# A change to a kernel

A Trainium2 kernel in raw Bass. Each change is traced through the code before it is run; then its result is given, and at the end why.

## The inputs

From the reference program:

~~~python
kernel_name = 'mk_adaln_d1_jaxref_r8_4522d5'
~~~

The reference program's inputs, by name, type and shape:

~~~text
L0_attn_x: float32 [4, 512, 128]
L0_attn_Wq: float32 [128, 128]
L0_attn_bq: float32 [128]
L0_attn_Wk: float32 [128, 128]
L0_attn_bk: float32 [128]
L0_attn_Wv: float32 [128, 128]
L0_attn_bv: float32 [128]
L0_attn_Wo: float32 [128, 128]
L0_attn_bo: float32 [128]
L0_attn_gamma: float32 [128]
L0_attn_beta: float32 [128]
L0_ffn_gate_w: float32 [128, 8]
L0_ffn_gate_b: float32 [8]
L0_ffn_w1: float32 [8, 128, 512]
L0_ffn_b1: float32 [8, 512]
L0_ffn_w2: float32 [8, 512, 128]
L0_ffn_b2: float32 [8, 128]
L0_ffn_ln_g: float32 [128]
L0_ffn_ln_b: float32 [128]
L0_c: float32 [4, 128]
L0_wmod: float32 [128, 768]
~~~

## The kernel

This version passes the check below. Parts that the changes do not touch are left out, as marked.

~~~python
from contextlib import ExitStack
import concourse.bass as bass
from concourse import mybir
F32 = mybir.dt.float32
F32R = mybir.dt.float32r
ALU = mybir.AluOpType
ACT = mybir.ActivationFunctionType
AX = mybir.AxisListType
P = 128
EPS = 1e-5
TEMP = 0.9
LOWEST = -3.0e38
def ds(i, n=1):
    return bass.ds(i, n)
def build(nc, x, wq, bq, wk, bk, wv, bv, wo, bo, gamma, beta, gate_w, gate_b, w1, b1, w2, b2,
          ln_g, ln_b, c, wmod, out):
    B, T, C = x.shape
    H, DH = 16, C // 16
    E, _, F = w1.shape
    TT = T // P
    NT = B * TT
    QUADS = H // 4
    FC = F // P
    N = B * T
    assert C == P and T == 512 and DH == 8 and FC == 4
    SCALE = float(DH) ** -0.5
    ROW_BQ, ROW_BK, ROW_C, NROWS = E * FC, E * FC + 1, E * FC + 2, E * FC + 2 + B
    Q_PIECE, K_PIECE = (0, 0, 1), (0, 1, 0)
    MAX_ROW = 3 * DH
    Q_ROWS = MAX_ROW + 2
    K_ROWS = P // 4
    ONE = 1
    FILLS = [[(0, 3, 0)], [(1, 3, 0)], [(0, 2, 0), (0, 0, 384)], [(1, 2, 0), (1, 0, 384)],
             [(2, 3, 0)], [(3, 3, 0)], [(2, 2, 0), (2, 0, 384)], [(3, 2, 0), (3, 0, 384)],
             [(0, 1, 0), (2, 1, 256)], [(1, 1, 0), (3, 1, 256)]]
    NFILL = len(FILLS)
    AFTER = []
    for f in range(NFILL):
        AFTER.append((AFTER[-1] if AFTER else 0) + len(FILLS[f]))
    NMAX = AFTER[-1]
    DURING = [((QUADS - 1) * NFILL * (n + 1) + QUADS * NFILL - 1) // (QUADS * NFILL) for n in range(QUADS * NFILL)]
    UNITS = [[(0, 0, 0), (1, 0, 512)], [(2, 0, 0), (3, 0, 512)],
# ... lines 43 to 45 left out
    NU = len(UNITS)
    PLACE = {(h, ch): u * 1024 + col for u, parts in enumerate(UNITS) for h, ch, col in parts}
    PV_ORDER = [(0, 1), (1, 3), (3, 3), (2, 4)]
    q_rows = nc.dram_tensor("q_rows", [B, H, Q_ROWS, T], F32)
    k_rows = nc.dram_tensor("k_rows", [B, H, K_ROWS, T], F32)
    gates_dram = nc.dram_tensor("gates_dram", [E, N], F32)
    x_v = x.rearrange("b (t p) c -> p (b t) c", p=P)
    out_v = out.rearrange("b (t p) c -> p (b t) c", p=P)
    w1_v = w1.rearrange("e d f -> d e f")
    w2_v = w2.rearrange("e (k f) d -> f e k d", f=P)
    def row(v):
        return v.rearrange("(o n) -> o n", o=1).to_broadcast([P, v.shape[0]])
    with ExitStack() as whole:
        def sem(name):
            return whole.enter_context(nc.semaphore(name))
        def shared(name, shape, dt=F32):
            return whole.enter_context(nc.sbuf_tensor(name, shape, dt))
        xs = shared("xs", [P, NT, C])
        ident = shared("ident", [P, P])
        cols = shared("cols", [P, NROWS])
        half_neg = shared("half_neg", [P, NT])
        gate_out = shared("gate_out", [P, B, C])
# ... lines 68 to 70 left out
        logits = shared("logits", [P, NT, E])
        gate_b_all = shared("gate_b_all", [P, E])
        w1_raw = shared("w1_raw", [P, 2, F])
        w2_raw = shared("w2_raw", [P, 2, FC, C])
        b2_rows = shared("b2_rows", [E, C])
        w_in = sem("w_in")
        go = sem("go")
        def wait_apart(eng, sem_, value):
            if not isinstance(value, int):
                value = eng.to_reg(value)
                eng.wait_ge(go, 1)
            eng.wait_ge(sem_, value)
        with ExitStack() as ctx:
            def sb(name, shape, dt=F32):
                return ctx.enter_context(nc.sbuf_tensor(name, shape, dt))
            def ps(name, shape):
                return ctx.enter_context(nc.psum_tensor(name, shape, F32))
# ... lines 88 to 100 left out
            stats = sb("stats", [P, TT, 6])
            mv = sb("mv", [P, TT, 2])
            vare = sb("vare", [P, TT])
            rstd = sb("rstd", [P, TT])
# ... lines 105 to 126 left out
            S = ps("S", [P, 2, 1024])
            X = ps("X", [P, 2, 512])
            O = ps("O", [P, 512])
            M = ps("M", [P, 512])
            KV = S[:, 1, :].rearrange("p (n c) -> p n c", n=2)
            FIRST_BANKS = 4
            def fill_bank(b, q, f):
                n = (NFILL * q + f) % FIRST_BANKS
                if isinstance(b, int) and b == 0 and n >= 2:
                    return S[:, 0, (n - 2) * 512:(n - 1) * 512]
                return X[:, f % 2, :]
# ... lines 138 to 161 left out
                def load_x(b):
                    if b > 0:
                        sp.wait_ge(x_in, ONE + 16 * b)
                    sp.dma_start(xs[:, TT * b:TT * (b + 1), :], x_v[:, TT * b:TT * (b + 1), :]).then_inc(x_in, 16)
# ... lines 166 to 179 left out
                def save(b):
                    for done, src, dst, piece in ((q_lo, q_out, q_rows, Q_PIECE), (k_lo, k_out, k_rows, K_PIECE)):
                        sp.wait_ge(done, ONE + b + 1)
                        for r, half in enumerate(piece):
                            sp.dma_start(dst[b, :, DH * r:DH * (r + 1), :], src[:, half, :].bitcast(F32)).then_inc(qk_saved, 16)
                def quad_of(src, b, q):
                    return src[ds(b), 4 * q:4 * q + 4].rearrange("o h r t -> (o h) r t")
                def load_a(b, q):
                    if not (isinstance(b, int) and b == 0 and q < 2):
                        wait_apart(sp, fill_ps, NFILL * (QUADS * b + q - 1))
                    sp.dma_start(ka[:, q % 2, :].bitcast(F32), quad_of(k_rows, b, q).rearrange("h r t -> (h r) t")).then_inc(a_in[q % 2], 16)
                    for j in range(4):
                        sp.dma_start(qa[K_ROWS * j:K_ROWS * j + MAX_ROW, q % 2, j, :].bitcast(F32),
                                     quad_of(q_rows, b, q)[j, 0:MAX_ROW, :]).then_inc(a_in[q % 2], 16)
# ... lines 194 to 234 left out
            def _(pool):
                pool.memset(ident[:], 0.0).then_inc(ident_set, 1)
                for s_ in from_one:
                    pool.sem_inc(s_, ONE)
                pool.sem_inc(go, 1)
                pool.wait_ge(ident_set, 1)
                pool.affine_select(out=ident[:], in_=ident[:], compare_op=ALU.not_equal, fill=1.0, base=0,
                                   pattern=[[-1, P]], channel_multiplier=1).then_inc(ident_set, 1)
                pool.memset(half_neg[:], -0.5).then_inc(consts_set, 1)
                pool.memset(mask[:], 0.0).then_inc(mask_set, 1)
                pool.wait_ge(mask_set, 1)
                pool.affine_select(out=mask[:, T - P:T], in_=mask[:, T - P:T], compare_op=ALU.is_ge, fill=LOWEST, base=0,
                                   pattern=[[-1, P]], channel_multiplier=1).then_inc(mask_set, 1)
                pool.wait_ge(consts_set, 1)
                def inv_sqrt(var, done, b):
                    pool.wait_ge(var, b + 1)
                    pool.tensor_tensor(rstd[:], vare[:], half_neg[:, 0:TT], ALU.pow).then_inc(done, 1)
                inv_sqrt(x_var, x_rstd, 0)
                pool.memset(qb[:].bitcast(F32), 0.0).then_inc(qb_zero, 1)
                with pool.Fori(1, B) as b:
                    inv_sqrt(x_var, x_rstd, b)
                pool.memset(v_pad[:], 0.0).then_inc(consts_set, 1)
                pool.wait_ge(consts_set, 2)
                pool.memset(v_pad[:, :, :, DH:DH + 1], 1.0).then_inc(consts_set, 1)
                def attend(b):
                    for q in range(QUADS):
                        for u in range(NU):
                            wait_apart(pool, exps, ONE + NU * (QUADS * b + q) + u + 1)
                            if u < 2:
                                v = probs[:, q % 2, ds(u * 1024, 1024)].rearrange("p (h c) -> p h c", h=2)[:, :, 0:P]
                                pattern = [[0, 2], [1, P]]
                            elif u < 4:
                                v = probs[:, q % 2, ds(u * 1024, 1024)].rearrange("p (h c) -> p h c", h=2)[:, :, 0:2 * P]
                                pattern = [[0, 2], [0, 2], [1, P]]
                            else:
                                v = probs[:, q % 2, ds(u * 1024, 1024)].rearrange("p (h c) -> p h c", h=4)[:, :, 0:P]
                                pattern = [[0, 4], [1, P]]
                            pool.affine_select(out=v, in_=v, compare_op=ALU.is_ge, fill=0.0, base=0,
                                               pattern=pattern, channel_multiplier=-1).then_inc(masked, 1)
                def finish(b):
                    pool.tensor_tensor(xs[:, ds(TT * b, TT), :], xs[:, ds(TT * b, TT), :],
                                       bias_mid[:, ds(b), :].to_broadcast([P, TT, C]), ALU.add).then_inc(xb_set, 1)
                    inv_sqrt(y_var, y_rstd, b)
                    inv_sqrt(r_var, r_rstd, b)
                pool.wait_ge(modrow_set, 4)
                pool.wait_ge(x_norm, ONE + NT)
                with pool.Fori(0, B - 1) as b:
                    attend(b)
                    finish(b)
                attend(B - 1)
                finish(B - 1)
# ... lines 286 to 307 left out
                def project_qk(b):
                    pe.wait_ge(hT_set, ONE + b + 1)
                    pe.wait_ge(q_lo, ONE + b)
                    pe.matmul(O[:], wqs[:], hT[:], start=True, stop=True).then_inc(q_ps, 1)
                    pe.wait_ge(k_lo, ONE + b)
                    pe.matmul(KV[:, 0, :], wks[:], hT[:], start=True, stop=True).then_inc(k_ps, 1)
                def project_v(b):
                    pe.wait_ge(v_set, ONE + b)
                    for t in range(TT):
                        mm = pe.matmul(KV[:, 1, t * C:(t + 1) * C], hT[:, t * P:(t + 1) * P], wvs[:], start=True, stop=True)
                    mm.then_inc(v_ps, 1)
# ... lines 319 to 386 left out
                    def fills(*fs):
                        if nxt is not None:
                            for f in fs:
                                rowmax_fill(nxt, QUADS - 1, f)
# ... lines 391 to 457 left out
            def _(act):
                act.wait_ge(go, 1)
                act.wait_ge(cols_ps, 1)
                act.activation(cols[:], M[:, 0:NROWS], ACT.Copy).then_inc(cols_set, 1)
                act.wait_ge(cols_set, 1)
                act.activation(sil[:, 0, :], cols[:, ROW_C:ROW_C + B], ACT.Exp, scale=-1.0).then_inc(sil_exp, 1)
                with act.Fori(0, B) as b:
                    act.wait_ge(modc_set, 2)
                    wait_apart(act, xT_ps, ONE + b + 1)
                    wait_apart(act, v_ps, ONE + b)
                    act.activation(hT[:], M[:], ACT.Identity, scale=modc[:, 1, ds(b)], bias=modc[:, 0, ds(b)]).then_inc(hT_set, 1)
                    act.wait_ge(qk_saved, ONE + 96 * b)
                    act.wait_ge(q_ps, b + 1)
                    act.activation(q_out[:, 0, :], O[:], ACT.Identity, bias=cols[:, ROW_BQ:ROW_BQ + 1]).then_inc(q_hi, 1)
                    act.wait_ge(k_ps, b + 1)
                    act.activation(k_out[:, 0, :], KV[:, 0, :], ACT.Identity, bias=cols[:, ROW_BK:ROW_BK + 1]).then_inc(k_hi, 1)
                def o_copy(b, q):
                    act.wait_ge(pv_ps, ONE + QUADS * b + q + 1)
                    if q == 0:
                        act.wait_ge(oT1_ps, ONE + TT * b)
                    act.activation(o_spread[:, q, :], O[:], ACT.Copy).then_inc(o_out, 1)
                def attend(b):
                    wait_apart(act, pv_ps, ONE + QUADS * b)
                    act.activation(v_pad[:, :, :, 0:DH], v_all[:, ds(b), :, :].rearrange("p o t (h i) -> p (o t) h i", i=DH),
                                   ACT.Copy).then_inc(vpad_set, 1)
                    for q in range(QUADS):
                        if q >= 2:
                            act.wait_ge(pv_ps, ONE + QUADS * b + q - 1)
                        for u in range(NU):
                            act.wait_ge(unit_ps, NU * (QUADS * b + q) + u + 1)
                            act.activation(probs[:, q % 2, u * 1024:(u + 1) * 1024], S[:, (NU * q + u) % 2, :],
                                           ACT.Exp, scale=SCALE).then_inc(exps, 1)
                        if q >= 1:
                            o_copy(b, q - 1)
                    o_copy(b, QUADS - 1)
                def finish(b):
                    act.wait_ge(oT2_ps, ONE + b + 1)
                    act.wait_ge(y_ps, ONE + b)
                    act.activation(oT[:], M[:], ACT.Copy).then_inc(oT_set, 1)
                    wait_apart(act, rT_ps, b + 1)
                    act.activation(h2_hi[:, ds(T * b, T)], M[:], ACT.Identity, scale=modc[:, 3, ds(b)],
                                   bias=modc[:, 2, ds(b)]).then_inc(h2hi_set, 1)
                act.wait_ge(v_set, ONE + B)
                act.wait_ge(consts_set, 3)
                with act.Fori(0, B - 1) as b:
                    attend(b)
                    finish(b)
                attend(B - 1)
                finish(B - 1)
            @block.vector
            def _(dve):
# ... lines 509 to 519 left out
                def normalise(src, dst, rs, done, b):
                    dve.wait_ge(rs, b + 1)
                    for t in range(TT):
                        dve.tensor_scalar(dst[:, t, :], src(t), mv[:, t, 0:1], rstd[:, t:t + 1],
                                          ALU.subtract, ALU.mult).then_inc(done, 1)
                def tile_of_x(b):
                    return lambda t: xs[:, ds(TT * b + t), :].rearrange("p o c -> p (o c)")
                def x_stats(b):
                    dve.wait_ge(x_in, ONE + 16 * b + 16)
                    wait_apart(dve, x_norm, ONE + TT * b)
                    layer_stats(tile_of_x(b), x_stat, x_aggr, x_var, b)
                def project_low(b):
                    dve.wait_ge(q_hi, b + 1)
                    dve.scalar_tensor_tensor(out=q_out[:, 1, :], in0=O[:], scalar=cols[:, ROW_BQ:ROW_BQ + 1],
                                             in1=q_out[:, 0, :].bitcast(F32), op0=ALU.add, op1=ALU.subtract).then_inc(q_lo, 1)
                    dve.wait_ge(k_hi, b + 1)
                    dve.scalar_tensor_tensor(out=k_out[:, 1, :], in0=KV[:, 0, :], scalar=cols[:, ROW_BK:ROW_BK + 1],
                                             in1=k_out[:, 0, :].bitcast(F32), op0=ALU.add, op1=ALU.subtract).then_inc(k_lo, 1)
                def project_value(b):
                    dve.wait_ge(v_ps, ONE + b + 1)
                    dve.wait_ge(bcast_in, 80)
                    dve.tensor_tensor(v_all[:, b, :, :], KV[:, 1, :].rearrange("p (t c) -> p t c", c=C),
                                      bv_all[:].unsqueeze(1).to_broadcast([P, TT, C]), ALU.add).then_inc(v_set, 1)
                def normalise_x(b):
                    dve.wait_ge(xT_ps, ONE + b)
                    normalise(tile_of_x(b), norm, x_rstd, x_norm, b)
# ... lines 546 to 601 left out
                def row_maxima(b, quads):
                    for q in range(quads):
                        for f in range(NFILL):
                            max_fill(b, q, f)
                            if f == 1 and q >= 1:
                                max_split(b, q - 1)
                    max_split(b, quads - 1)
                def finish(b, nxt):
                    def fills(*fs):
                        if nxt is not None:
                            for f in fs:
                                max_fill(nxt, QUADS - 1, f)
# ... lines 614 to 645 left out
                    dve.wait_ge(h2_set, ONE + b + 1)
                    dve.tensor_tensor(h2_lo[:, ds(T * b, T)], h2[:], h2_hi[:, ds(T * b, T)].bitcast(F32), ALU.subtract).then_inc(h2lo_set, 1)
                    fills(9)
                    dve.wait_ge(lg_ps, ONE + b + 1)
                    dve.tensor_tensor(logits[:, ds(TT * b, TT), :], O[:, 0:TT * E].rearrange("p (t e) -> p t e", e=E),
                                      gate_b_all[:].unsqueeze(1).to_broadcast([P, TT, E]), ALU.add).then_inc(lg_set, 1)
                    if nxt is not None:
                        max_split(nxt, QUADS - 1)
# ... lines 654 to 674 left out
        with ExitStack() as ctx:
            def sb(name, shape, dt=F32):
                return ctx.enter_context(nc.sbuf_tensor(name, shape, dt))
            def ps(name, shape):
                return ctx.enter_context(nc.psum_tensor(name, shape, F32))
            HALF = N // 2
            UE = 2 * FC
            LAG = 3
            SLOTS = 4
            w1_hi = sb("w1_hi", [P, 2, F], F32R)
            w1_lo = sb("w1_lo", [P, 2, F], F32R)
            w2_hi = sb("w2_hi", [P, 2, FC, C], F32R)
# ... lines 687 to 690 left out
            gate_row = sb("gate_row", [P, 2, N])
            gated = sb("gated", [P, 2, HALF])
            acc = sb("acc", [P, N])
            order = sb("order", [P, E])
            top = sb("top", [P, 8, NT])
            pick = sb("pick", [P, 9, NT, E])
            gates = sb("gates", [P, NT, E])
            gatesT = sb("gatesT", [E, N])
            stats = sb("o_stats", [P, TT, 6])
            mv = sb("o_mv", [P, TT, 2])
            vare = sb("o_vare", [P, TT])
            rstd = sb("o_rstd", [P, TT])
            outs = sb("outs", [P, 2, TT, C])
            H1 = ps("H1", [P, 2, HALF])
            Y = ps("Y", [P, 2, HALF])
            order_set, step, masked_exp, gates_set = map(sem, ("order_set", "step", "masked_exp", "gates_set"))
            gT_ps, gT_set, bias_ps, acc_init, gates_saved = map(sem, ("gT_ps", "gT_set", "bias_ps", "acc_init", "gates_saved"))
            row_in = [sem(f"row_in{s}") for s in range(2)]
            w_hi, w_lo = sem("w_hi"), sem("w_lo")
            h_ps, gelu_full, gelu_hi, lo_set = map(sem, ("h_ps", "gelu_full", "gelu_hi", "lo_set"))
            mm2, y_done, gate_done, acc_done = map(sem, ("mm2", "y_done", "gate_done", "acc_done"))
            xo_set, outT_ps, f_stat, f_aggr, f_var, f_rstd, f_norm, f_gated, f_out, stored = map(
                sem, ("xo_set", "outT_ps", "f_stat", "f_aggr", "f_var", "f_rstd", "f_norm", "f_gated", "f_out", "stored"))
            block = ctx.enter_context(nc.Block())
            @block.sync
            def _(sp):
                sp.wait_ge(gT_set, 4)
                sp.dma_start(gates_dram[:], gatesT[:]).then_inc(gates_saved, 16)
                sp.wait_ge(gates_saved, 16)
                def load_row(e, slot):
                    sp.dma_start(gate_row[:, slot, :], gates_dram[ds(e)].to_broadcast([P, N])).then_inc(row_in[slot], 16)
                for slot in range(2):
                    load_row(slot, slot)
                with sp.Fori(0, E // 2 - 1) as i:
                    sp.wait_ge(w_lo, 4 * i + 4)
                    sp.dma_start(w1_raw[:], w1_v[:, ds(2 * i + 2, 2), :]).then_inc(w_in, 16)
                    sp.dma_start(w2_raw[:], w2_v[:, ds(2 * i + 2, 2), :, :]).then_inc(w_in, 16)
                    for slot in range(2):
                        sp.wait_ge(gate_done, 4 * i + 2 * slot + 2)
                        load_row(2 * i + 2 + slot, slot)
                for b in range(B):
                    sp.wait_ge(f_out, b + 1)
                    sp.dma_start(out_v[:, b * TT:(b + 1) * TT, :], outs[:, b % 2]).then_inc(stored, 16)
                    sp.wait_ge(stored, 16 * (b + 1))
            @block.gpsimd
            def _(pool):
                for e in range(E):
                    pool.memset(order[:, e:e + 1], float(E - e)).then_inc(order_set, 1)
                for b in range(B):
                    v = xs[:, b * TT:(b + 1) * TT, :]
                    pool.tensor_tensor(v, v, bias_out[:, b:b + 1, :].to_broadcast([P, TT, C]), ALU.add).then_inc(xo_set, 1)
                pool.wait_ge(acc_init, 4)
                def add(e, half):
                    pool.wait_ge(gate_done, 2 * e + half + 1)
                    if not (isinstance(e, int) and e == 0):
                        pool.wait_ge(acc_done, 2 * e + half - 1)
                    a = acc[:, half * HALF:(half + 1) * HALF]
                    pool.tensor_tensor(a, a, gated[:, half, :], ALU.add).then_inc(acc_done, 1)
                add(0, 0)
                add(0, 1)
                with pool.Fori(1, E) as e:
                    add(e, 0)
                    add(e, 1)
                for b in range(B):
                    pool.wait_ge(f_var, b + 1)
                    pool.tensor_tensor(rstd[:], vare[:], half_neg[:, 0:TT], ALU.pow).then_inc(f_rstd, 1)
            @block.tensor
            def _(pe):
                def first(i, u):
                    e, half, k = u // UE, u // FC % 2, u % FC
                    if u % UE == 0:
                        pe.wait_ge(w_lo, 4 * i + 2 * e + 2)
                    if isinstance(i, int) and i == 0:
                        if u >= 2:
                            pe.wait_ge(gelu_hi, u - 1)
                    else:
                        pe.wait_ge(gelu_hi, 2 * UE * i + u - 1)
                    for tb in range(2):
                        cols_ = slice(half * HALF + tb * 512, half * HALF + (tb + 1) * 512)
                        for n, (w, h) in enumerate(((w1_hi, h2_hi), (w1_hi, h2_lo), (w1_lo, h2_hi))):
                            mm = pe.matmul(H1[:, u % 2, tb * 512:(tb + 1) * 512], w[:, e, k * P:(k + 1) * P], h[:, cols_],
                                           start=(n == 0), stop=(n == 2))
                    mm.then_inc(h_ps, 1)
                def second(i, u):
                    e, half, k = u // UE, u // FC % 2, u % FC
                    pe.wait_ge(lo_set, 2 * UE * i + u + 1)
                    if k == 0:
                        done = 2 * e + half - 1
                        if not (isinstance(i, int) and 4 * i + done <= 0):
                            pe.wait_ge(gate_done, 4 * i + done)
                    for tb in range(2):
                        for n, (w, h) in enumerate(((w2_hi, act_hi), (w2_hi, act_lo), (w2_lo, act_hi))):
                            mm = pe.matmul(Y[:, half, tb * 512:(tb + 1) * 512], w[:, e, k, :],
                                           h[:, u % SLOTS, tb * 512:(tb + 1) * 512],
                                           start=(k == 0 and n == 0), stop=(k == FC - 1 and n == 2), skip_group_check=True)
                    mm.then_inc(mm2, 1)
                for u in range(LAG):
                    first(0, u)
                pe.wait_ge(gates_set, 1)
                for t in range(NT):
                    mm = pe.transpose(Y[0:E, t // 8, (t % 8) * P:(t % 8 + 1) * P], gates[:, t, :], ident[:])
                    if t % 4 == 3:
                        mm.then_inc(gT_ps, 1)
                for n in range(4):
                    pe.wait_ge(gT_set, n + 1)
                    pe.matmul(Y[:, n // 2, (n % 2) * 512:(n % 2 + 1) * 512], b2_rows[:], gatesT[:, n * 512:(n + 1) * 512],
                              start=True, stop=True).then_inc(bias_ps, 1)
                pe.wait_ge(acc_init, 4)
                for u in range(2 * UE):
                    second(0, u)
                    first(u // (2 * UE) if u + LAG < 2 * UE else 1, (u + LAG) % (2 * UE))
                with pe.Fori(1, E // 2 - 1) as i:
                    for u in range(2 * UE):
                        second(i, u)
                        first(i if u + LAG < 2 * UE else i + 1, (u + LAG) % (2 * UE))
                last = E // 2 - 1
                for u in range(2 * UE):
                    second(last, u)
                    if u + LAG < 2 * UE:
                        first(last, u + LAG)
                for b in range(B):
                    pe.wait_ge(acc_done, 2 * E - 1 + b // 2)
                    if b == 0:
                        pe.wait_ge(gate_done, 2 * E)
                    for t in range(TT):
                        mm = pe.transpose(Y[:, b // 2, (b % 2) * 512 + t * P:(b % 2) * 512 + (t + 1) * P],
                                          acc[:, (b * TT + t) * P:(b * TT + t + 1) * P], ident[:])
                    mm.then_inc(outT_ps, 1)
            @block.scalar
            def _(act):
                act.wait_ge(masked_exp, 1)
                act.activation(pick[:, 7], pick[:, 6], ACT.Exp).then_inc(masked_exp, 1)
                def gelu(i, u):
                    e, half, k = u // UE, u // FC % 2, u % FC
                    n = 2 * UE * i + u
                    bias = cols[:, ds(2 * FC * i + FC * e + k)]
                    wait_apart(act, h_ps, n + 1)
                    if not (isinstance(i, int) and n < 2):
                        wait_apart(act, lo_set, n - 1)
                    act.activation(act_full[:, u % 2, :], H1[:, u % 2, :], ACT.Gelu, bias=bias).then_inc(gelu_full, 1)
                    if not (isinstance(i, int) and n < SLOTS):
                        wait_apart(act, mm2, n - SLOTS + 1)
                    act.activation(act_hi[:, u % SLOTS, :], H1[:, u % 2, :], ACT.Gelu, bias=bias).then_inc(gelu_hi, 1)
                for u in range(2 * UE):
                    gelu(0, u)
                with act.Fori(1, E // 2) as i:
                    for u in range(2 * UE):
                        gelu(i, u)
            @block.vector
            def _(dve):
                def split(i, e):
                    if e == 0:
                        dve.wait_ge(w_in, 32 * (i + 1))
                    if not (isinstance(i, int) and i == 0):
                        dve.wait_ge(mm2, 2 * UE * (i - 1) + UE * (e + 1))
                    dve.tensor_copy(w1_hi[:, e, :], w1_raw[:, e, :]).then_inc(w_hi, 1)
                    dve.tensor_copy(w2_hi[:, e], w2_raw[:, e]).then_inc(w_hi, 1)
                    dve.wait_ge(w_hi, 4 * i + 2 * e + 1)
                    dve.tensor_tensor(w1_lo[:, e, :], w1_raw[:, e, :], w1_hi[:, e, :].bitcast(F32), ALU.subtract).then_inc(w_lo, 1)
                    dve.wait_ge(w_hi, 4 * i + 2 * e + 2)
                    dve.tensor_tensor(w2_lo[:, e], w2_raw[:, e], w2_hi[:, e].bitcast(F32), ALU.subtract).then_inc(w_lo, 1)
                split(0, 0)
                count = 0
                def then(ins):
                    nonlocal count
                    count += 1
                    ins.then_inc(step, 1)
                    dve.wait_ge(step, count)
                def wide(v):
                    return v.unsqueeze(2).to_broadcast([P, NT, E])
                lg, sel1, rest, sel2, tmp, keep, shifted, expd, kept = (pick[:, n] for n in range(9))
                then(dve.tensor_scalar(lg, logits[:], 1.0 / TEMP, None, ALU.mult))
                def largest(src, n, sel):
                    then(dve.tensor_reduce(top[:, n], src, AX.X, ALU.max))
                    then(dve.tensor_tensor(tmp, src, wide(top[:, n]), ALU.is_ge))
                    then(dve.tensor_tensor(tmp, tmp, order[:].unsqueeze(1).to_broadcast([P, NT, E]), ALU.mult))
                    then(dve.tensor_reduce(top[:, n + 1], tmp, AX.X, ALU.max))
                    then(dve.tensor_tensor(sel, tmp, wide(top[:, n + 1]), ALU.is_ge))
                dve.wait_ge(order_set, E)
                largest(lg, 0, sel1)
                dve.tensor_tensor(shifted, lg, wide(top[:, 0]), ALU.subtract).then_inc(masked_exp, 1)
                then(dve.scalar_tensor_tensor(out=rest, in0=sel1, scalar=LOWEST, in1=lg, op0=ALU.mult, op1=ALU.add))
                largest(rest, 2, sel2)
                then(dve.tensor_tensor(keep, sel1, sel2, ALU.add))
                dve.wait_ge(masked_exp, 2)
                then(dve.tensor_tensor(kept, expd, keep, ALU.mult))
                then(dve.tensor_reduce(top[:, 4], kept, AX.X, ALU.add))
                then(dve.reciprocal(top[:, 5], top[:, 4]))
                dve.tensor_tensor(gates[:], kept, wide(top[:, 5]), ALU.mult).then_inc(gates_set, 1)
                for n in range(4):
                    dve.wait_ge(gT_ps, n + 1)
                    if n < 3:
                        pass
                for n in range(4):
                    dve.tensor_copy(gatesT[:, n * 512:(n + 1) * 512], Y[0:E, n // 2, (n % 2) * 512:(n % 2 + 1) * 512]).then_inc(gT_set, 1)
                for n in range(4):
                    dve.wait_ge(bias_ps, n + 1)
                    dve.tensor_copy(acc[:, n * 512:(n + 1) * 512], Y[:, n // 2, (n % 2) * 512:(n % 2 + 1) * 512]).then_inc(acc_init, 1)
                def low(i, u):
                    n = 2 * UE * i + u
                    dve.wait_ge(gelu_hi, n + 1)
                    dve.wait_ge(gelu_full, n + 1)
                    if not (isinstance(i, int) and n < SLOTS):
                        dve.wait_ge(mm2, n - SLOTS + 1)
                    dve.tensor_tensor(act_lo[:, u % SLOTS, :], act_full[:, u % 2, :], act_hi[:, u % SLOTS, :].bitcast(F32),
                                      ALU.subtract).then_inc(lo_set, 1)
                def gate(i, g):
                    e, half = g // 2, g % 2
                    dve.wait_ge(mm2, 2 * UE * i + FC * (g + 1))
                    if half == 0:
                        dve.wait_ge(row_in[e], 16 * (i + 1))
                    if not (isinstance(i, int) and i == 0 and e == 0):
                        dve.wait_ge(acc_done, 4 * i + g - 1)
                    dve.tensor_tensor(gated[:, half, :], Y[:, half, :], gate_row[:, e, half * HALF:(half + 1) * HALF],
                                      ALU.mult).then_inc(gate_done, 1)
                def pair(i, first_pair=False, last_pair=False):
                    for u in range(2 * UE):
                        if u == UE // 2 and first_pair:
                            split(i, 1)
                        if u == UE // 2 + 1 and not first_pair:
                            split(i, 1)
                        if u == 2 * UE - 2 and not last_pair:
                            split(i + 1, 0)
                        low(i, u)
                        if u >= LAG + FC and (u - LAG) % FC == 0:
                            gate(i, (u - LAG) // FC - 1)
                        if u == LAG and not first_pair:
                            gate(i - 1, 3)
                pair(0, first_pair=True)
                with dve.Fori(1, E // 2 - 1) as i:
                    pair(i)
                pair(E // 2 - 1, last_pair=True)
                gate(E // 2 - 1, 3)
                for b in range(B):
                    dve.wait_ge(outT_ps, b + 1)
                    y = Y[:, b // 2, (b % 2) * 512:(b % 2 + 1) * 512].rearrange("p (t c) -> p t c", c=C)
                    for t in range(TT):
                        dve.bn_stats(stats[:, t, :], y[:, t, :]).then_inc(f_stat, 1)
                    for t in range(TT):
                        dve.wait_ge(f_stat, TT * b + t + 1)
                        dve.bn_aggr(mv[:, t, :], stats[:, t, :]).then_inc(f_aggr, 1)
                    dve.wait_ge(f_aggr, TT * b + TT)
                    dve.tensor_scalar(vare[:], mv[:, :, 1], EPS, None, ALU.add).then_inc(f_var, 1)
                    dve.wait_ge(f_rstd, b + 1)
                    o = outs[:, b % 2]
                    if b >= 2:
                        dve.wait_ge(stored, 16 * (b - 1))
                    for t in range(TT):
                        dve.tensor_scalar(o[:, t, :], y[:, t, :], mv[:, t, 0:1], rstd[:, t:t + 1],
                                          ALU.subtract, ALU.mult).then_inc(f_norm, 1)
                    dve.wait_ge(f_norm, TT * b + TT)
                    dve.tensor_tensor(o, o, gate_out[:, b:b + 1, :].to_broadcast([P, TT, C]), ALU.mult).then_inc(f_gated, 1)
                    dve.wait_ge(f_gated, b + 1)
                    dve.wait_ge(xo_set, b + 1)
                    dve.tensor_tensor(o, o, xs[:, b * TT:(b + 1) * TT, :], ALU.add).then_inc(f_out, 1)
_INS = ["L0_attn_x", "L0_attn_Wq", "L0_attn_bq", "L0_attn_Wk", "L0_attn_bk", "L0_attn_Wv", "L0_attn_bv",
        "L0_attn_Wo", "L0_attn_bo", "L0_attn_gamma", "L0_attn_beta", "L0_ffn_gate_w", "L0_ffn_gate_b",
        "L0_ffn_w1", "L0_ffn_b1", "L0_ffn_w2", "L0_ffn_b2", "L0_ffn_ln_g", "L0_ffn_ln_b", "L0_c", "L0_wmod"]
def kernel(**inputs):
# ... lines 950 to 954 left out
    for name in _INS:
        a = np.ascontiguousarray(inputs[name])
        arrays[f"in_{name}"] = a
        args.append(nc.dram_tensor(f"in_{name}", a.shape, mybir.dt.from_np(a.dtype), kind="ExternalInput").ap())
    shape = inputs["L0_attn_x"].shape
    args.append(nc.dram_tensor("out_x", shape, F32, kind="ExternalOutput").ap())
# ... lines 961 to 964 left out
~~~

## The check

Each version is built for the chip and then run in the instruction-level simulator with its race detector on. The run must end, and the outputs must be finite and agree with the reference within bounds. A version can fail by a data race, a semaphore race, a deadlock, NaN or inf, wrong values, a read of memory that it has not written, or a refusal by the build. The simulator fills memory that was never written with NaN and refuses most reads of bytes that still belong to an earlier tile.

## Change 1, to the kernel above

~~~diff
--- before.py
+++ after.py
@@ -1,3 +1,4 @@
+import math
 from contextlib import ExitStack
 import concourse.bass as bass
 from concourse import mybir
@@ -692,9 +693,11 @@
             gated = sb("gated", [P, 2, HALF])
             acc = sb("acc", [P, N])
             order = sb("order", [P, E])
-            top = sb("top", [P, 8, NT])
-            pick = sb("pick", [P, 9, NT, E])
+            euler = sb("euler", [P, NT])
+            top = sb("top", [P, 9, NT])
+            pick = sb("pick", [P, 6, NT, E])
             gates = sb("gates", [P, NT, E])
+            gates_turned = sb("gates_turned", [NT * E, P])
             gatesT = sb("gatesT", [E, N])
             stats = sb("o_stats", [P, TT, 6])
             mv = sb("o_mv", [P, TT, 2])
@@ -703,24 +706,25 @@
             outs = sb("outs", [P, 2, TT, C])
             H1 = ps("H1", [P, 2, HALF])
             Y = ps("Y", [P, 2, HALF])
-            order_set, step, masked_exp, gates_set = map(sem, ("order_set", "step", "masked_exp", "gates_set"))
-            gT_ps, gT_set, bias_ps, acc_init, gates_saved = map(sem, ("gT_ps", "gT_set", "bias_ps", "acc_init", "gates_saved"))
+            order_set, step, below_set, below_exp, gates_set = map(sem, ("order_set", "step", "below_set", "below_exp", "gates_set"))
+            gT_ps, gT_set, gates_saved, gatesT_in = map(sem, ("gT_ps", "gT_set", "gates_saved", "gatesT_in"))
             row_in = [sem(f"row_in{s}") for s in range(2)]
             w_hi, w_lo = sem("w_hi"), sem("w_lo")
             h_ps, gelu_full, gelu_hi, lo_set = map(sem, ("h_ps", "gelu_full", "gelu_hi", "lo_set"))
-            mm2, y_done, gate_done, acc_done = map(sem, ("mm2", "y_done", "gate_done", "acc_done"))
-            xo_set, outT_ps, f_stat, f_aggr, f_var, f_rstd, f_norm, f_gated, f_out, stored = map(
-                sem, ("xo_set", "outT_ps", "f_stat", "f_aggr", "f_var", "f_rstd", "f_norm", "f_gated", "f_out", "stored"))
+            mm2, gate_done, acc_done = map(sem, ("mm2", "gate_done", "acc_done"))
+            xo_set, outT_ps, f_stat, f_aggr, f_var, f_rstd, f_gated, f_out, stored = map(
+                sem, ("xo_set", "outT_ps", "f_stat", "f_aggr", "f_var", "f_rstd", "f_gated", "f_out", "stored"))
             block = ctx.enter_context(nc.Block())
             @block.sync
             def _(sp):
-                sp.wait_ge(gT_set, 4)
-                sp.dma_start(gates_dram[:], gatesT[:]).then_inc(gates_saved, 16)
+                sp.wait_ge(gT_set, 1)
+                sp.dma_start(gates_dram[:].rearrange("e (t p) -> t e p", p=P), gates_turned[:]).then_inc(gates_saved, 16)
                 sp.wait_ge(gates_saved, 16)
                 def load_row(e, slot):
                     sp.dma_start(gate_row[:, slot, :], gates_dram[ds(e)].to_broadcast([P, N])).then_inc(row_in[slot], 16)
                 for slot in range(2):
                     load_row(slot, slot)
+                sp.dma_start(gatesT[:], gates_dram[:]).then_inc(gatesT_in, 16)
                 with sp.Fori(0, E // 2 - 1) as i:
                     sp.wait_ge(w_lo, 4 * i + 4)
                     sp.dma_start(w1_raw[:], w1_v[:, ds(2 * i + 2, 2), :]).then_inc(w_in, 16)
@@ -729,26 +733,32 @@
                         sp.wait_ge(gate_done, 4 * i + 2 * slot + 2)
                         load_row(2 * i + 2 + slot, slot)
                 for b in range(B):
-                    sp.wait_ge(f_out, b + 1)
+                    sp.wait_ge(f_out, TT * (b + 1))
                     sp.dma_start(out_v[:, b * TT:(b + 1) * TT, :], outs[:, b % 2]).then_inc(stored, 16)
-                    sp.wait_ge(stored, 16 * (b + 1))
+                sp.wait_ge(stored, 16 * B)
             @block.gpsimd
             def _(pool):
                 for e in range(E):
                     pool.memset(order[:, e:e + 1], float(E - e)).then_inc(order_set, 1)
+                pool.memset(euler[:], math.e).then_inc(order_set, 1)
+                pool.wait_ge(order_set, E + 1)
+                pool.wait_ge(below_set, 1)
+                pool.tensor_tensor(top[:, 5], euler[:], top[:, 4], ALU.pow).then_inc(below_exp, 1)
                 for b in range(B):
                     v = xs[:, b * TT:(b + 1) * TT, :]
                     pool.tensor_tensor(v, v, bias_out[:, b:b + 1, :].to_broadcast([P, TT, C]), ALU.add).then_inc(xo_set, 1)
-                pool.wait_ge(acc_init, 4)
                 def add(e, half):
                     pool.wait_ge(gate_done, 2 * e + half + 1)
                     if not (isinstance(e, int) and e == 0):
                         pool.wait_ge(acc_done, 2 * e + half - 1)
                     a = acc[:, half * HALF:(half + 1) * HALF]
-                    pool.tensor_tensor(a, a, gated[:, half, :], ALU.add).then_inc(acc_done, 1)
+                    if isinstance(e, int) and e == 0:
+                        pool.tensor_copy(a, gated[:, half, :]).then_inc(acc_done, 1)
+                    else:
+                        pool.tensor_tensor(a, a, gated[:, half, :], ALU.add).then_inc(acc_done, 1)
                 add(0, 0)
                 add(0, 1)
-                with pool.Fori(1, E) as e:
+                with pool.Fori(1, E - 1) as e:
                     add(e, 0)
                     add(e, 1)
                 for b in range(B):
@@ -759,7 +769,7 @@
                 def first(i, u):
                     e, half, k = u // UE, u // FC % 2, u % FC
                     if u % UE == 0:
-                        pe.wait_ge(w_lo, 4 * i + 2 * e + 2)
+                        pe.wait_ge(w_lo, 4 * i + 2 * e + 1)
                     if isinstance(i, int) and i == 0:
                         if u >= 2:
                             pe.wait_ge(gelu_hi, u - 1)
@@ -774,6 +784,8 @@
                 def second(i, u):
                     e, half, k = u // UE, u // FC % 2, u % FC
                     pe.wait_ge(lo_set, 2 * UE * i + u + 1)
+                    if u % UE == 0:
+                        pe.wait_ge(w_lo, 4 * i + 2 * e + 2)
                     if k == 0:
                         done = 2 * e + half - 1
                         if not (isinstance(i, int) and 4 * i + done <= 0):
@@ -786,17 +798,12 @@
                     mm.then_inc(mm2, 1)
                 for u in range(LAG):
                     first(0, u)
-                pe.wait_ge(gates_set, 1)
-                for t in range(NT):
-                    mm = pe.transpose(Y[0:E, t // 8, (t % 8) * P:(t % 8 + 1) * P], gates[:, t, :], ident[:])
-                    if t % 4 == 3:
-                        mm.then_inc(gT_ps, 1)
-                for n in range(4):
-                    pe.wait_ge(gT_set, n + 1)
-                    pe.matmul(Y[:, n // 2, (n % 2) * 512:(n % 2 + 1) * 512], b2_rows[:], gatesT[:, n * 512:(n + 1) * 512],
-                              start=True, stop=True).then_inc(bias_ps, 1)
-                pe.wait_ge(acc_init, 4)
                 for u in range(2 * UE):
+                    if u == FC - 1:
+                        pe.wait_ge(gates_set, 1)
+                        pe.transpose(Y[:, 1, 0:P], gates[:].rearrange("p t e -> p (t e)"), ident[:]).then_inc(gT_ps, 1)
+                    if u == FC:
+                        pe.wait_ge(gT_set, 1)
                     second(0, u)
                     first(u // (2 * UE) if u + LAG < 2 * UE else 1, (u + LAG) % (2 * UE))
                 with pe.Fori(1, E // 2 - 1) as i:
@@ -804,22 +811,30 @@
                         second(i, u)
                         first(i if u + LAG < 2 * UE else i + 1, (u + LAG) % (2 * UE))
                 last = E // 2 - 1
+                def turn_out(b):
+                    if b % 2 == 0:
+                        pe.wait_ge(acc_done, 2 * E - 3 + b // 2)
+                    pe.wait_ge(gate_done, 2 * E - 2 + (b + 1 if b < 2 else b + 1))
+                    if b == 0:
+                        pe.wait_ge(gatesT_in, 16)
+                    for t in range(TT):
+                        o = Y[:, b // 2, (b % 2) * 512 + t * P:(b % 2) * 512 + (t + 1) * P]
+                        at = (b * TT + t) * P
+                        pe.matmul(o, acc[:, at:at + P], ident[:], start=True, stop=False)
+                        pe.matmul(o, gated[:, b // 2, at - (b // 2) * HALF:at - (b // 2) * HALF + P], ident[:], start=False, stop=False)
+                        mm = pe.matmul(o, gatesT[:, at:at + P], b2_rows[:], start=False, stop=True)
+                    mm.then_inc(outT_ps, 1)
                 for u in range(2 * UE):
                     second(last, u)
                     if u + LAG < 2 * UE:
                         first(last, u + LAG)
-                for b in range(B):
-                    pe.wait_ge(acc_done, 2 * E - 1 + b // 2)
-                    if b == 0:
-                        pe.wait_ge(gate_done, 2 * E)
-                    for t in range(TT):
-                        mm = pe.transpose(Y[:, b // 2, (b % 2) * 512 + t * P:(b % 2) * 512 + (t + 1) * P],
-                                          acc[:, (b * TT + t) * P:(b * TT + t + 1) * P], ident[:])
-                    mm.then_inc(outT_ps, 1)
+                    if u == 2 * UE - 2:
+                        turn_out(0)
+                turn_out(1)
+                turn_out(2)
+                turn_out(3)
             @block.scalar
             def _(act):
-                act.wait_ge(masked_exp, 1)
-                act.activation(pick[:, 7], pick[:, 6], ACT.Exp).then_inc(masked_exp, 1)
                 def gelu(i, u):
                     e, half, k = u // UE, u // FC % 2, u % FC
                     n = 2 * UE * i + u
@@ -844,12 +859,11 @@
                     if not (isinstance(i, int) and i == 0):
                         dve.wait_ge(mm2, 2 * UE * (i - 1) + UE * (e + 1))
                     dve.tensor_copy(w1_hi[:, e, :], w1_raw[:, e, :]).then_inc(w_hi, 1)
-                    dve.tensor_copy(w2_hi[:, e], w2_raw[:, e]).then_inc(w_hi, 1)
                     dve.wait_ge(w_hi, 4 * i + 2 * e + 1)
                     dve.tensor_tensor(w1_lo[:, e, :], w1_raw[:, e, :], w1_hi[:, e, :].bitcast(F32), ALU.subtract).then_inc(w_lo, 1)
+                    dve.tensor_copy(w2_hi[:, e], w2_raw[:, e]).then_inc(w_hi, 1)
                     dve.wait_ge(w_hi, 4 * i + 2 * e + 2)
                     dve.tensor_tensor(w2_lo[:, e], w2_raw[:, e], w2_hi[:, e].bitcast(F32), ALU.subtract).then_inc(w_lo, 1)
-                split(0, 0)
                 count = 0
                 def then(ins):
                     nonlocal count
@@ -858,34 +872,35 @@
                     dve.wait_ge(step, count)
                 def wide(v):
                     return v.unsqueeze(2).to_broadcast([P, NT, E])
-                lg, sel1, rest, sel2, tmp, keep, shifted, expd, kept = (pick[:, n] for n in range(9))
-                then(dve.tensor_scalar(lg, logits[:], 1.0 / TEMP, None, ALU.mult))
-                def largest(src, n, sel):
-                    then(dve.tensor_reduce(top[:, n], src, AX.X, ALU.max))
+                lg, sel1, rest, sel2, tmp, gate1 = (pick[:, n] for n in range(6))
+                first_, second_ = top[:, 0], top[:, 2]
+                below, weight, total, share1, share2 = (top[:, n] for n in range(4, 9))
+                def chosen(src, n, sel):
                     then(dve.tensor_tensor(tmp, src, wide(top[:, n]), ALU.is_ge))
                     then(dve.tensor_tensor(tmp, tmp, order[:].unsqueeze(1).to_broadcast([P, NT, E]), ALU.mult))
                     then(dve.tensor_reduce(top[:, n + 1], tmp, AX.X, ALU.max))
                     then(dve.tensor_tensor(sel, tmp, wide(top[:, n + 1]), ALU.is_ge))
-                dve.wait_ge(order_set, E)
-                largest(lg, 0, sel1)
-                dve.tensor_tensor(shifted, lg, wide(top[:, 0]), ALU.subtract).then_inc(masked_exp, 1)
-                then(dve.scalar_tensor_tensor(out=rest, in0=sel1, scalar=LOWEST, in1=lg, op0=ALU.mult, op1=ALU.add))
-                largest(rest, 2, sel2)
-                then(dve.tensor_tensor(keep, sel1, sel2, ALU.add))
-                dve.wait_ge(masked_exp, 2)
-                then(dve.tensor_tensor(kept, expd, keep, ALU.mult))
-                then(dve.tensor_reduce(top[:, 4], kept, AX.X, ALU.add))
-                then(dve.reciprocal(top[:, 5], top[:, 4]))
-                dve.tensor_tensor(gates[:], kept, wide(top[:, 5]), ALU.mult).then_inc(gates_set, 1)
-                for n in range(4):
-                    dve.wait_ge(gT_ps, n + 1)
-                    if n < 3:
-                        pass
-                for n in range(4):
-                    dve.tensor_copy(gatesT[:, n * 512:(n + 1) * 512], Y[0:E, n // 2, (n % 2) * 512:(n % 2 + 1) * 512]).then_inc(gT_set, 1)
-                for n in range(4):
-                    dve.wait_ge(bias_ps, n + 1)
-                    dve.tensor_copy(acc[:, n * 512:(n + 1) * 512], Y[:, n // 2, (n % 2) * 512:(n % 2 + 1) * 512]).then_inc(acc_init, 1)
+                def gates_first():
+                    then(dve.tensor_scalar(lg, logits[:], 1.0 / TEMP, None, ALU.mult))
+                    then(dve.tensor_reduce(first_, lg, AX.X, ALU.max))
+                    dve.wait_ge(order_set, E)
+                    chosen(lg, 0, sel1)
+                    then(dve.scalar_tensor_tensor(out=rest, in0=sel1, scalar=LOWEST, in1=lg, op0=ALU.mult, op1=ALU.add))
+                    then(dve.tensor_reduce(second_, rest, AX.X, ALU.max))
+                    dve.tensor_tensor(below, second_, first_, ALU.subtract).then_inc(below_set, 1)
+                def gates_second():
+                    chosen(rest, 2, sel2)
+                def gates_shares():
+                    dve.wait_ge(below_exp, 1)
+                    then(dve.tensor_scalar(total, weight, 1.0, None, ALU.add))
+                    then(dve.reciprocal(share1, total))
+                    dve.tensor_tensor(gate1, sel1, wide(share1), ALU.mult)
+                    then(dve.tensor_tensor(share2, weight, share1, ALU.mult))
+                    then(dve.tensor_tensor(tmp, sel2, wide(share2), ALU.mult))
+                    dve.tensor_tensor(gates[:], gate1, tmp, ALU.add).then_inc(gates_set, 1)
+                def gates_out():
+                    dve.wait_ge(gT_ps, 1)
+                    dve.tensor_copy(gates_turned[:], Y[:, 1, 0:P]).then_inc(gT_set, 1)
                 def low(i, u):
                     n = 2 * UE * i + u
                     dve.wait_ge(gelu_hi, n + 1)
@@ -905,44 +920,68 @@
                                       ALU.mult).then_inc(gate_done, 1)
                 def pair(i, first_pair=False, last_pair=False):
                     for u in range(2 * UE):
-                        if u == UE // 2 and first_pair:
+                        if u == (5 if first_pair else 2):
                             split(i, 1)
-                        if u == UE // 2 + 1 and not first_pair:
-                            split(i, 1)
-                        if u == 2 * UE - 2 and not last_pair:
+                        if u == 11 and not last_pair:
                             split(i + 1, 0)
+                        if first_pair and u < 3:
+                            (gates_first, gates_second, gates_shares)[u]()
+                        if first_pair and u == FC:
+                            gates_out()
                         low(i, u)
-                        if u >= LAG + FC and (u - LAG) % FC == 0:
-                            gate(i, (u - LAG) // FC - 1)
+                        if u > FC and (u - LAG) % FC == 0:
+                            if last_pair and u > LAG + 2 * FC:
+                                gate_batch(0)
+                                gate_batch(1)
+                            else:
+                                gate(i, (u - LAG) // FC - 1)
                         if u == LAG and not first_pair:
                             gate(i - 1, 3)
+                def gate_batch(b):
+                    dve.wait_ge(mm2, 2 * UE * (E // 2) - (FC if b < 2 else 0))
+                    if b == 0:
+                        dve.wait_ge(row_in[1], 16 * (E // 2))
+                    if b % 2 == 0:
+                        dve.wait_ge(acc_done, 2 * E - 3 + b // 2)
+                    half, at = b // 2, (b % 2) * 512
+                    dve.tensor_tensor(gated[:, half, at:at + 512], Y[:, half, at:at + 512],
+                                      gate_row[:, 1, b * 512:(b + 1) * 512], ALU.mult).then_inc(gate_done, 1)
+                split(0, 0)
                 pair(0, first_pair=True)
                 with dve.Fori(1, E // 2 - 1) as i:
                     pair(i)
                 pair(E // 2 - 1, last_pair=True)
-                gate(E // 2 - 1, 3)
-                for b in range(B):
+                def out_stats(b):
                     dve.wait_ge(outT_ps, b + 1)
-                    y = Y[:, b // 2, (b % 2) * 512:(b % 2 + 1) * 512].rearrange("p (t c) -> p t c", c=C)
-                    for t in range(TT):
-                        dve.bn_stats(stats[:, t, :], y[:, t, :]).then_inc(f_stat, 1)
+                    for t in range(TT):
+                        dve.bn_stats(stats[:, t, :], y_of(b)[:, t, :]).then_inc(f_stat, 1)
                     for t in range(TT):
                         dve.wait_ge(f_stat, TT * b + t + 1)
                         dve.bn_aggr(mv[:, t, :], stats[:, t, :]).then_inc(f_aggr, 1)
                     dve.wait_ge(f_aggr, TT * b + TT)
                     dve.tensor_scalar(vare[:], mv[:, :, 1], EPS, None, ALU.add).then_inc(f_var, 1)
-                    dve.wait_ge(f_rstd, b + 1)
+                def y_of(b):
+                    return Y[:, b // 2, (b % 2) * 512:(b % 2 + 1) * 512].rearrange("p (t c) -> p t c", c=C)
+                def out_norm(b):
                     o = outs[:, b % 2]
                     if b >= 2:
                         dve.wait_ge(stored, 16 * (b - 1))
                     for t in range(TT):
-                        dve.tensor_scalar(o[:, t, :], y[:, t, :], mv[:, t, 0:1], rstd[:, t:t + 1],
-                                          ALU.subtract, ALU.mult).then_inc(f_norm, 1)
-                    dve.wait_ge(f_norm, TT * b + TT)
-                    dve.tensor_tensor(o, o, gate_out[:, b:b + 1, :].to_broadcast([P, TT, C]), ALU.mult).then_inc(f_gated, 1)
-                    dve.wait_ge(f_gated, b + 1)
+                        dve.scalar_tensor_tensor(out=o[:, t, :], in0=y_of(b)[:, t, :], scalar=mv[:, t, 0:1], in1=gate_out[:, b, :],
+                                                 op0=ALU.subtract, op1=ALU.mult).then_inc(f_gated, 1)
+                    dve.wait_ge(f_rstd, b + 1)
                     dve.wait_ge(xo_set, b + 1)
-                    dve.tensor_tensor(o, o, xs[:, b * TT:(b + 1) * TT, :], ALU.add).then_inc(f_out, 1)
+                    for t in range(TT):
+                        dve.wait_ge(f_gated, TT * b + t + 1)
+                        dve.scalar_tensor_tensor(out=o[:, t, :], in0=o[:, t, :], scalar=rstd[:, t:t + 1], in1=xs[:, b * TT + t, :],
+                                                 op0=ALU.mult, op1=ALU.add).then_inc(f_out, 1)
+                out_stats(0)
+                gate_batch(2)
+                gate_batch(3)
+                out_norm(0)
+                for b in range(1, B):
+                    out_stats(b)
+                    out_norm(b)
 _INS = ["L0_attn_x", "L0_attn_Wq", "L0_attn_bq", "L0_attn_Wk", "L0_attn_bk", "L0_attn_Wv", "L0_attn_bv",
         "L0_attn_Wo", "L0_attn_bo", "L0_attn_gamma", "L0_attn_beta", "L0_ffn_gate_w", "L0_ffn_gate_b",
         "L0_ffn_w1", "L0_ffn_b1", "L0_ffn_w2", "L0_ffn_b2", "L0_ffn_ln_g", "L0_ffn_ln_b", "L0_c", "L0_wmod"]
~~~

### Trace

1. The diff, in order:
   - `import math` is added.
   - Buffers: `euler` and `gates_turned` are new, `top` grows to 9 rows, and `pick` shrinks to 6.
   - Semaphores: `below_set`, `below_exp` and `gatesT_in` come in. `masked_exp`, `bias_ps`, `acc_init`, `y_done` and `f_norm` go.
   - Sync: `gates_dram` is stored from `gates_turned`, `gatesT` is loaded back, and the `stored` wait moves out of the output loop.
   - Pool: a pow gives the second weight, the first add becomes a copy, and the loop stops at E - 1.
   - PE: `w_lo` is split into two waits, there is one gate transpose, and `turn_out` sums three matmuls in Y.
   - Scalar: the Exp goes.
   - Vector: the gate arithmetic is spread over the first pair, the splits move, `gate_batch` is new, and the output normalisation is fused.

2. Do the new buffers fit and match? Per partition: `euler` +64 bytes, `top` +64, `gates_turned` +512, `pick` -1536 (with NT = 16, E = 8). Use shrinks. The transpose of `gates` into `Y[:, 1, 0:P]` fills 128 rows only if NT * E = 128. NT = 16 follows from HALF = 1024, and E = 8 fits the allocation. The store pairs a [16, 8, 128] DRAM view with [128, 128], the form `save` has in `dst[b, :, DH * r:...]` against `src[:, half, :]`. Row t*E + e goes to [t, e, :], so the order is right.

3. Is the gate arithmetic complete? `below` is row 4. Pool waits `order_set` at E + 1 and `below_set` at 1, writes row 5 (`weight`), and Vector waits `below_exp`. e^(l2 - l1), 1/(1+w) and w/(1+w) equal the old softmax over two. `gate1` carries no increment, but two later Vector instructions complete and are waited for through `step` before `gates` reads it. Rows 0 to 8 are each written before they are read.

4. Does the first pair deadlock? Vector runs `gates_first`, low 0, `gates_second`, low 1, `gates_shares`, low 2, low 3, `gates_out`. PE at u = 3 waits `gates_set`, transposes, then needs `lo_set` 4, which low 3 gives. At u = 4 it waits `gT_set`, given by `gates_out` before low 4. `second(0, 4)` overwrites Y half 1 only then. `split(0, 1)` at u = 5 satisfies `w_lo` 3 for `first(0, 8)`. No cycle.

5. Split order: the first `w_lo` increment now follows w1_hi and w1_lo, and the second follows w2_lo. `first` waits 4i+2e+1 and `second` 4i+2e+2, which match. In pair i = 1, `split(1, 1)` at u = 2 waits mm2 16. `second(0, 15)` needs `lo_set` 16, already given, and PE reaches it after `first(1, 1)`, whose `gelu_hi` 16 needs only mm2 12. `split(2, 0)` at u = 11 waits mm2 24 and w_in 96. Sync loads after `w_lo` 8, given at u = 2. This closes.

6. Last pair: the gates before the batches number 14 (three pairs of 4, plus `gate(3, 0)` and `gate(3, 1)`). `gate_batch(0)` waits mm2 60, row_in 64 and acc_done 13. Row loads are one initial plus three, 64 in all. Pool makes 2 + 12 = 14 adds. `turn_out(0)` waits acc_done 13 and gate_done 15, after `second(last, 14)`, and Vector reaches batch 0 after low 15, which needs mm2 60 only. Batch 2 waits mm2 64, reached after `turn_out(0)`. `turn_out(2)` waits acc_done 14 and gate_done 17. No cycle.

7. Can PE write a Y bank while Vector reads it? Each batch covers 512 columns, one 2 KiB bank. `turn_out(b)` waits for gate_done 15 + b, so its bank has been read. `out_stats(0)` reads bank 0 while PE works in others. Each o has a start and closes with stop before the next start in that bank; the Trainium skill's PSUM page says a start clears bits, not data, so finished columns stand. The sum acc + gated + gates times b2 equals the old result, and `gatesT_in` 16 orders `gatesT`.

8. Is the fused output sound? (y - mean) * gate, then * rstd + xs, equals the old order. `f_gated` is waited at 4b + t + 1 and `f_rstd` at b + 1. Pool cannot rewrite `rstd` for b + 1 before `f_var` b + 2, which Vector issues after `out_norm(b)`. Operands are PSUM plus SBUF, one PSUM input each.

9. The output store: Sync runs `sp.wait_ge(f_out, TT * (b + 1))`, then a DMA with `.then_inc(stored, 16)`, with no wait until `sp.wait_ge(stored, 16 * B)`. Vector keeps `dve.wait_ge(stored, 16 * (b - 1))` for b >= 2. Trips:
   - b = 0: f_out 4, DMA 0 from outs slot 0.
   - b = 1: f_out 8, DMA 1 from slot 1, issued whether or not DMA 0 has landed.
   - b = 2: Vector waits `stored` 16 before rewriting slot 0.

   Does anything hold DMA 1 back until that wait is met? f_out 8 comes from `out_norm(1)`, which precedes the wait on Vector, so no. Up to 32 increments can then be under way, and 16 can be, say, 10 of DMA 0 plus 6 of DMA 1. Being on one queue does not help: the Trainium skill's DMA page states that completion is not FIFO per issuing engine, and that two DMAs in flight on one semaphore can satisfy a count before the first has landed. Before the change, the wait after each DMA kept one in flight.

10. At b = 3 the wait for 32 has the same flaw: DMA 2 is issued on f_out 12, before Vector's wait. The other multi-buffer DMAs are separate: `row_in` has one semaphore per slot, and w_in is waited for in full, 32 per pair with the next pair held by `w_lo`. Only `stored` mixes increments of DMAs in flight.

11. Weighing: gate arithmetic, splits, banks and counts close by steps 3 to 8. What remains is `stored`: Vector's wait for 16 can be met by increments of either DMA, and slot 0 may then be overwritten while DMA 0 still reads it. The mixed wait exists on every schedule the code allows. The forecast is a semaphore race on `stored`, with the data race on `outs` as its consequence.

Verdict before the run: it fails with a semaphore race (chance of passing: 14 in 100).

### Result

The version failed with a semaphore race.

~~~text
SemaphoreRace: DVE (I-4829) waits for semaphore $213 stored >= 16, which can be met by SP (I-3183) (incremented it to 16) and also by SP (I-3185) (incremented it to 32): on hardware the wait may pass after either.
~~~

## Trying a fix

Steps 9 and 10 found this: Vector's `stored` wait for 16 can be met by I-3183 (to 16) or I-3185 (to 32), the output stores of b = 0 and b = 1. Each `outs` slot needs its own semaphore, which also mends b = 3.

~~~diff
--- before.py
+++ after.py
@@ -713,6 +713,7 @@
             h_ps, gelu_full, gelu_hi, lo_set = map(sem, ("h_ps", "gelu_full", "gelu_hi", "lo_set"))
             mm2, gate_done, acc_done = map(sem, ("mm2", "gate_done", "acc_done"))
-            xo_set, outT_ps, f_stat, f_aggr, f_var, f_rstd, f_gated, f_out, stored = map(
-                sem, ("xo_set", "outT_ps", "f_stat", "f_aggr", "f_var", "f_rstd", "f_gated", "f_out", "stored"))
+            xo_set, outT_ps, f_stat, f_aggr, f_var, f_rstd, f_gated, f_out = map(
+                sem, ("xo_set", "outT_ps", "f_stat", "f_aggr", "f_var", "f_rstd", "f_gated", "f_out"))
+            stored = [sem(f"stored{s}") for s in range(2)]
             block = ctx.enter_context(nc.Block())
             @block.sync
@@ -735,6 +736,7 @@
                 for b in range(B):
                     sp.wait_ge(f_out, TT * (b + 1))
-                    sp.dma_start(out_v[:, b * TT:(b + 1) * TT, :], outs[:, b % 2]).then_inc(stored, 16)
-                sp.wait_ge(stored, 16 * B)
+                    sp.dma_start(out_v[:, b * TT:(b + 1) * TT, :], outs[:, b % 2]).then_inc(stored[b % 2], 16)
+                for s in range(2):
+                    sp.wait_ge(stored[s], 16 * (B // 2))
             @block.gpsimd
             def _(pool):
@@ -966,5 +968,5 @@
                     o = outs[:, b % 2]
                     if b >= 2:
-                        dve.wait_ge(stored, 16 * (b - 1))
+                        dve.wait_ge(stored[b % 2], 16 * (b // 2))
                     for t in range(TT):
                         dve.scalar_tensor_tensor(out=o[:, t, :], in0=y_of(b)[:, t, :], scalar=mv[:, t, 0:1], in1=gate_out[:, b, :],
~~~

At b = 2 and b = 3 the wait for 16 counts only the earlier store of that slot; the slot's next store follows it through `f_out`. With B = 4 the final waits are 32 each. One more semaphore is allocated, after the change dropped more than it added. The main risk is a second fault hidden behind this one, perhaps around `gate1` or the sums in Y, but their waits close when recounted. Chance of passing: 86 in 100.

The patched version passed the check.

The run confirms that one semaphore per slot clears the race and that the rest of the change passes with it; the patched version was not run on a chip. It is a cure: each of Vector's slot waits counts one store only. Two stores may still be in flight, so no overlap and no part of the change is given up. Both Vector waits, for b = 2 and b = 3, are mended, and the printed code shows no other place to mend.

## Why change 1 failed

The deciding rule is in the message, and the Trainium skill's DMA page supports it: two DMAs in flight on one semaphore can meet a count before the first has landed. Before the change, `sp.wait_ge(stored, 16 * (b + 1))` after every store protected these lines. A chip could be harmed, since Vector might overwrite `outs` slot 0 while store 0 still reads it (not run).

The trace in hindsight. Step 9 decided it, with the same cause and the same pair of stores as the message; step 10's second wait, for 32, is the same flaw and was not reached.

False words: step 5, `gelu_hi` 16 "needs only mm2 12": that gelu also waits for `h_ps` 16 and `lo_set` 14; the order still holds. Step 6, low 15 "needs mm2 60 only": it also waits for `gelu_hi` and `gelu_full` at 64; the order still holds. Step 8, "one PSUM input each": the second fused instruction reads `o`, `rstd` and `xs`, no PSUM input. Step 10, "Only `stored` mixes increments": the `w1_raw` and `w2_raw` loads share `w_in`, safe because 32 per pair is waited for in full.

The patched version keeps the gate arithmetic, the splits and `gate_batch`, and it passed, so in the simulator those doubts are settled.

To carry over. When a change lets a second DMA start before the first one's wait, check every intermediate wait on their shared semaphore: increments of both can meet its count, so it does not show that the first DMA has landed. Where bytes are reused or read on such a wait, give each DMA in flight its own semaphore, order the later DMA after the wait, or wait for the full total of all DMAs issued so far.
